# The mask seeding of the transposed scores in the attention phase: full-height matmuls replaced by two 64-row halves, with a new semaphore and new call sites

A Trainium2 kernel in raw Bass, reviewed for correctness before it was run.

## The reference

~~~python
import numpy as np
import jax
import jax.numpy as jnp
def _softmax(x, axis=-1):
    return jax.nn.softmax(x, axis=axis)
def _gelu(x):
    return jax.nn.gelu(x, approximate=True)
def _silu(x):
    return jax.nn.silu(x)
def _sigmoid(x):
    return jax.nn.sigmoid(x)
def _layernorm(x, axis=-1, eps=1e-05):
    m = jnp.mean(x, axis=axis, keepdims=True)
    v = jnp.var(x, axis=axis, keepdims=True)
    return (x - m) / jnp.sqrt(v + eps)
def _scatter_add(tgt, idx, src, axis=0):
    return tgt.at[idx].add(src)
def _segment_sum(src, seg, n):
    return jax.ops.segment_sum(src, seg, n)
kernel_name = 'mk_xattn_ffn_d1_seqx_r4_e6dd6f'
def setup_inputs(seed: int=0):
    np.random.seed(seed)
    _w = jnp.asarray
    def _rec_inputs():
        import jax
        import jax.numpy as jnp
        _rk = jax.random.key(seed)
        x = 7.22e-05 + 1 * jax.random.normal(jax.random.fold_in(_rk, 1), (32, 128, 512), jnp.float32)
        _lenS = 128 - jax.random.randint(jax.random.fold_in(_rk, 7), (32,), 0, max(1, 128 // 4) + 1, jnp.int32)
        _lenS2 = 128 - jax.random.randint(jax.random.fold_in(_rk, 8), (32,), 0, max(1, 128 // 4) + 1, jnp.int32)
        _ctx_2048P = jax.random.normal(jax.random.fold_in(_rk, 12), (32, 16, 512), jnp.float32)
        _ctx_2048c = jax.random.dirichlet(jax.random.fold_in(_rk, 512), 0.3 * jnp.ones((16,), jnp.float32), (32, 128))
        _ctx_2048t = jnp.einsum('bsk,bkd->bsd', _ctx_2048c, _ctx_2048P)
        _ctx_2048t = _ctx_2048t * jax.lax.rsqrt(jnp.mean(jnp.square(_ctx_2048t)) + 1e-12) * 0.953939
        ctx_2048 = 0.00424091 + 1.0017 * (_ctx_2048t + 0.3 * jax.random.normal(jax.random.fold_in(_rk, 612), (32, 128, 512), jnp.float32))
        _validS = jnp.arange(128)[None, :] < _lenS[:, None]
        _validS2 = jnp.arange(128)[None, :] < _lenS2[:, None]
        _causal = jnp.tril(jnp.ones((128, 128), dtype=bool))
        mask_Bx1xSxS_fk0 = jnp.where(jnp.broadcast_to(_validS[:, None, None, :], (32, 1, 128, 128)), -1000000000.0, 0.0).astype(jnp.float32)
        return (x, ctx_2048, mask_Bx1xSxS_fk0)
    x, ctx_2048, mask_Bx1xSxS_fk0 = _rec_inputs()
    def _L0_xattn_setup():
        import jax, jax.numpy as jnp
        import numpy as np
        import math
        B, S, HID, H = (2, 512, 512, 32)
        D = HID // H
        AL = 10
        def _rope_tables(seq_len, dim, dtype):
            inv_freq = 1.0 / 10000.0 ** (np.arange(0, dim, 2, dtype=np.float32) / dim)
            t = np.arange(seq_len, dtype=np.float32)
            freqs = np.outer(t, inv_freq)
            emb = np.concatenate([freqs, freqs], -1)
            return (jnp.asarray(np.cos(emb), dtype), jnp.asarray(np.sin(emb), dtype))
        def _rotate_half(x):
            x1, x2 = jnp.split(x, 2, axis=-1)
            return jnp.concatenate([-x2, x1], axis=-1)
        key = jax.random.key(seed)
        ks = jax.random.split(key, 8)
        hidden_states = jax.random.normal(ks[0], (B, S, HID), dtype=jnp.float32)
        adapter = jax.random.normal(ks[1], (B, AL, HID), dtype=jnp.float32)
        causal = jnp.tril(jnp.ones((S, S), dtype=bool))
        attention_mask = jnp.broadcast_to(jnp.where(causal, 0.0, -1000000000.0).astype(jnp.float32)[None, None], (B, 1, S, S))
        scale = 0.02
        Wq = jax.random.normal(ks[2], (HID, HID), dtype=jnp.float32) * scale
        Wk = jax.random.normal(ks[3], (HID, HID), dtype=jnp.float32) * scale
        Wv = jax.random.normal(ks[4], (HID, HID), dtype=jnp.float32) * scale
        Wo = jax.random.normal(ks[5], (HID, HID), dtype=jnp.float32) * scale
        gate = jax.random.normal(ks[6], (1, H, 1, 1), dtype=jnp.float32) * 0.1
        return {'hidden_states': hidden_states, 'attention_mask': attention_mask, 'adapter': adapter, 'Wq': Wq, 'Wk': Wk, 'Wv': Wv, 'Wo': Wo, 'gate': gate}
    _L0_xattn_all = _L0_xattn_setup()
    _L0_xattn_in = {k: v for k, v in _L0_xattn_all.items() if k in ('Wq', 'Wk', 'Wv', 'Wo', 'gate')}
    del _L0_xattn_all
    def _L0_ffn_setup():
        import jax, jax.numpy as jnp
        import numpy as np
        H = 512
        I = 352
        E = 8
        K = 2
        B, S = (4, 512)
        def _moe(x, router_w, w1, w2):
            b, s, h = x.shape
            xf = x.reshape(-1, h)
            T = xf.shape[0]
            logits = xf @ router_w.T
            topk_vals, topk_idx = jax.lax.top_k(logits, K)
            topk_w = jax.nn.softmax(topk_vals, axis=-1)
            exp_id = topk_idx.reshape(-1)
            exp_w = topk_w.reshape(-1)
            order = jnp.argsort(exp_id)
            x_sorted = xf[order // K]
            counts = jnp.bincount(exp_id, length=E).astype(jnp.int32)
            y1 = jax.lax.ragged_dot(x_sorted, jnp.swapaxes(w1, 1, 2), counts)
            gate, up = jnp.split(y1, 2, axis=-1)
            y_act = jax.nn.silu(gate) * up
            y2 = jax.lax.ragged_dot(y_act, jnp.swapaxes(w2, 1, 2), counts)
            inv = jnp.argsort(order)
            y_pairs = y2[inv] * exp_w[:, None]
            y = y_pairs.reshape(T, K, h).sum(axis=1)
            return y.reshape(b, s, h)
        key = jax.random.key(seed)
        k1, k2, k3, k4 = jax.random.split(key, 4)
        x = jax.random.normal(k1, (B, S, H), dtype=jnp.float32)
        router_w = jax.random.normal(k2, (E, H), dtype=jnp.float32) * 0.02
        w1 = jax.random.normal(k3, (E, 2 * I, H), dtype=jnp.float32) * 0.02
        w2 = jax.random.normal(k4, (E, H, I), dtype=jnp.float32) * 0.02
        return {'x': x, 'router_w': router_w, 'w1': w1, 'w2': w2}
    _L0_ffn_all = _L0_ffn_setup()
    _L0_ffn_in = {k: v for k, v in _L0_ffn_all.items() if k in ('router_w', 'w1', 'w2')}
    del _L0_ffn_all
    return {'x': x, 'ctx_2048': ctx_2048, 'mask_Bx1xSxS_fk0': mask_Bx1xSxS_fk0, 'L0_xattn_Wq': _L0_xattn_in['Wq'], 'L0_xattn_Wk': _L0_xattn_in['Wk'], 'L0_xattn_Wv': _L0_xattn_in['Wv'], 'L0_xattn_Wo': _L0_xattn_in['Wo'], 'L0_xattn_gate': _L0_xattn_in['gate'], 'L0_ffn_router_w': _L0_ffn_in['router_w'], 'L0_ffn_w1': _L0_ffn_in['w1'], 'L0_ffn_w2': _L0_ffn_in['w2']}
def reference(x, ctx_2048, mask_Bx1xSxS_fk0, L0_xattn_Wq, L0_xattn_Wk, L0_xattn_Wv, L0_xattn_Wo, L0_xattn_gate, L0_ffn_router_w, L0_ffn_w1, L0_ffn_w2):
    import jax
    import jax.numpy as jnp
    def _L0_xattn_ref(hidden_states, attention_mask, adapter, Wq, Wk, Wv, Wo, gate):
        import jax, jax.numpy as jnp
        import numpy as np
        import math
        B, S, HID, H = (2, 512, 512, 32)
        D = HID // H
        AL = 10
        def _rope_tables(seq_len, dim, dtype):
            inv_freq = 1.0 / 10000.0 ** (np.arange(0, dim, 2, dtype=np.float32) / dim)
            t = np.arange(seq_len, dtype=np.float32)
            freqs = np.outer(t, inv_freq)
            emb = np.concatenate([freqs, freqs], -1)
            return (jnp.asarray(np.cos(emb), dtype), jnp.asarray(np.sin(emb), dtype))
        def _rotate_half(x):
            x1, x2 = jnp.split(x, 2, axis=-1)
            return jnp.concatenate([-x2, x1], axis=-1)
        bsz, q_len, hid = hidden_states.shape
        n_heads = gate.shape[1]
        head_dim = hid // n_heads
        inv_sqrt_d = 1.0 / math.sqrt(head_dim)
        def split_heads(x, length):
            return x.reshape(bsz, length, n_heads, head_dim).transpose(0, 2, 1, 3)
        q = split_heads(hidden_states @ Wq, q_len)
        k = split_heads(hidden_states @ Wk, q_len)
        v = split_heads(hidden_states @ Wv, q_len)
        cos, sin = _rope_tables(q_len, head_dim, q.dtype)
        q = q * cos + _rotate_half(q) * sin
        k = k * cos + _rotate_half(k) * sin
        scores = jnp.einsum('bhqd,bhkd->bhqk', q, k) * inv_sqrt_d
        scores = scores + attention_mask
        scores = jnp.maximum(scores, jnp.finfo(scores.dtype).min)
        w = jax.nn.softmax(scores.astype(jnp.float32), axis=-1).astype(q.dtype)
        attn_output = jnp.einsum('bhqk,bhkd->bhqd', w, v)
        adapter_len = adapter.shape[1]
        a_k = split_heads(adapter @ Wk, adapter_len)
        a_v = split_heads(adapter @ Wv, adapter_len)
        a_scores = jnp.einsum('bhqd,bhkd->bhqk', q, a_k) * inv_sqrt_d
        a_scores = jnp.tanh(gate) * jax.nn.softmax(a_scores.astype(jnp.float32), axis=-1).astype(q.dtype)
        attn_output = attn_output + jnp.einsum('bhqk,bhkd->bhqd', a_scores, a_v)
        attn_output = attn_output.transpose(0, 2, 1, 3).reshape(bsz, q_len, hid)
        return attn_output @ Wo
    def _L0_ffn_ref(x, router_w, w1, w2):
        import jax, jax.numpy as jnp
        import numpy as np
        H = 512
        I = 352
        E = 8
        K = 2
        B, S = (4, 512)
        def _moe(x, router_w, w1, w2):
            b, s, h = x.shape
            xf = x.reshape(-1, h)
            T = xf.shape[0]
            logits = xf @ router_w.T
            topk_vals, topk_idx = jax.lax.top_k(logits, K)
            topk_w = jax.nn.softmax(topk_vals, axis=-1)
            exp_id = topk_idx.reshape(-1)
            exp_w = topk_w.reshape(-1)
            order = jnp.argsort(exp_id)
            x_sorted = xf[order // K]
            counts = jnp.bincount(exp_id, length=E).astype(jnp.int32)
            y1 = jax.lax.ragged_dot(x_sorted, jnp.swapaxes(w1, 1, 2), counts)
            gate, up = jnp.split(y1, 2, axis=-1)
            y_act = jax.nn.silu(gate) * up
            y2 = jax.lax.ragged_dot(y_act, jnp.swapaxes(w2, 1, 2), counts)
            inv = jnp.argsort(order)
            y_pairs = y2[inv] * exp_w[:, None]
            y = y_pairs.reshape(T, K, h).sum(axis=1)
            return y.reshape(b, s, h)
        return _moe(x, router_w, w1, w2)
    x = x + _L0_xattn_ref(_layernorm(x, axis=-1), mask_Bx1xSxS_fk0, ctx_2048, L0_xattn_Wq, L0_xattn_Wk, L0_xattn_Wv, L0_xattn_Wo, L0_xattn_gate)
    x = x + _L0_ffn_ref(_layernorm(x, axis=-1), L0_ffn_router_w, L0_ffn_w1, L0_ffn_w2)
    return x
_drawn_inputs = setup_inputs
def setup_inputs(seed=0):
    import zlib
    import numpy as np
    out = dict(_drawn_inputs(seed))
    spreads = {}
    factors = {'ctx_2048': 5.567, 'L0_xattn_Wq': 4.652, 'L0_xattn_Wk': 4.655, 'L0_xattn_gate': 4.49}
    for name, (base, spread) in spreads.items():
        noise = np.random.default_rng([zlib.crc32(name.encode()), seed]).standard_normal(out[name].shape)
        drawn = base * np.exp(spread * noise) if base else spread * noise
        out[name] = jnp.asarray(drawn.astype(out[name].dtype))
    for name, factor in factors.items():
        out[name] = (out[name] * factor).astype(out[name].dtype)
    return out
~~~

## The kernel before

This version passed the check below.

Parts that the change does not touch are left out, as marked.

~~~python
from contextlib import ExitStack
import numpy as np
import concourse.bass as bass
from concourse import mybir
F32, F32R, F16 = mybir.dt.float32, mybir.dt.float32r, mybir.dt.float16
BF16, I32, U32 = mybir.dt.bfloat16, mybir.dt.int32, mybir.dt.uint32
ALU, ACT, AX = mybir.AluOpType, mybir.ActivationFunctionType, mybir.AxisListType
P = 128
NB = 32
T = NB * P
D = 512
NC_ = D // P
NH = 32
HD = D // NH
NE = 8
F = 352
FCH = [(0, 128), (128, 128), (256, 96)]
WS = 64.0
YS = 16.0
EPS = 1e-5
PAIRS = NH // 2
GROUPS = NH // 4
VW = HD + 1
VC = 32
LB = 4
SLOTS = 2 * T // P + NE - 1
TAB = 16
TERMS = ((0, 0), (0, 1), (1, 0))
OCTETS = NH // 8
RING = 5
HALVES = ((0, 0), (1, 1), (1, 0), (0, 1))
class Batch:
    def __init__(self, it, off, unroll=2):
        self.it, self.off, self.unroll = it, off, unroll
        self.n = unroll * it + off
        self.par = off % 2
    def shift(self, d):
        return Batch(self.it, self.off + d, self.unroll)
    def use(self, buffers):
        return self.unroll // buffers * self.it + self.off // buffers
class Event:
    def __init__(self, sem, per=1):
        self.sem, self.per = sem, per
    def at(self, batch, k=None):
        value = self.per * batch.n + (self.per if k is None else k)
        return max(value, 0) if isinstance(value, int) else value
class ListRows:
    def __init__(self, sem):
# ... lines 49 to 51 left out
class Loaded:
# ... lines 53 to 56 left out
    def at(self, batch):
        value = 16 * batch.use(len(self.sems)) + 16
        return max(value, 0) if isinstance(value, int) else value
def attention_phase(nc, ctx, dram, keep):
    def sb(name, shape, dt):
        return ctx.enter_context(nc.sbuf_tensor(name, shape, dt))
    def ps(name, shape, dt):
        return ctx.enter_context(nc.psum_tensor(name, shape, dt))
    def ev(name, per=1):
        return Event(keep["semaphores"].enter_context(nc.semaphore(name)), per)
    def ld(name, n):
        return Loaded([keep["semaphores"].enter_context(nc.semaphore(f"{name}{k}")) for k in range(n)])
# ... lines 69 to 73 left out
    wq, wk, wv, wo = wts
    identr = sb("identr", [P, P], F32R)
    ident_bf = sb("ident_bf", [P, P], BF16)
    tri = sb("tri", [P, P], BF16)
# ... lines 78 to 84 left out
    msk = sb("msk", [P, 2, P], F32)
    mskp = sb("mskp", [P, 2, 2, P], F32R)
    stat = sb("stat", [P, 2, 8], F32)
    mv = sb("mv", [P, 2, 4], F32)
# ... lines 89 to 119 left out
    key = sb("key", [P, 2, NE], F32)
    lowest = sb("lowest", [P, 2], F32)
    gap = sb("gap", [P, 4], F32)
    w2nd = sb("w2nd", [P, 1], F32)
    iota8 = sb("iota8", [P, NE], F32)
    ebase = sb("ebase", [P, NE], F32)
    oh = sb("oh", [P, 2, NE], F32)
    sel = sb("sel", [P, NE], BF16)
    unsel = sb("unsel", [P, NE], F32)
    wsel = sb("wsel", [P, NE], F32)
    tok = sb("tok", [P, 2], F32)
    chosen = sb("chosen", [P, 2, NE], F32)
    place = sb("place", [P, 2], F32)
    pos = sb("pos", [P, NE], F32)
    posi = sb("posi", [P, NE], I32)
    row = sb("row", [P, NE, 2], F32)
    st = [ps(f"st{k}", [P, 4, P], F32) for k in range(2)]
    av = [ps(f"av{k}", [P, 4, P], F32) for k in range(2)]
    ma = [ps(f"ma{k}", [P, 512], F32) for k in range(2)]
    md = [ps(f"md{k}", [P, 512], F32) for k in range(2)]
    sm = [bank[:, :].rearrange("p (a n) -> p a n", a=4) for bank in md]
    def half(bank):
        return bank[:, :].bitcast(F16).rearrange("p (a n) -> p a n", a=8)
    x_in, c_in, m_in, w_in = ld("x_in", 2), ld("c_in", 1), ld("m_in", 2), ld("w_in", 1)
    xr_in = ld("xr_in", 2)
    out_st, h2_st = ld("out_st", 1), ld("h2_st", 1)
    list_st, list_held, list_pad = ListRows(ev("list_st").sem), ev("list_held"), ld("list_pad", 1)
    pad_on, pad_c = ev("pad_on"), ev("pad_c")
    const_in, wt_in = ld("const_in", 1), [ld(f"wt_in{k}", 1) for k in range(4)]
    pool_c, dve_c, act_c = ev("pool_c"), ev("dve_c"), ev("act_c")
    iot_d = ev("iot_d")
    wt_hi, wt_lo = ev("wt_hi"), ev("wt_lo")
    x_part = ev("x_part", 2)
    x_ve, x_rs, x_n = (ev(n) for n in ("x_ve", "x_rs", "x_n"))
    x_hi, x_lo, x_tp, x_T = ev("x_hi"), ev("x_lo"), ev("x_tp"), ev("x_T")
    c_hi, c_lo = ev("c_hi"), ev("c_lo")
    ak_p, av_p, q_p, k_p, v_p = (ev(n) for n in ("ak_p", "av_p", "q_p", "k_p", "v_p"))
    ak_hi, ak_lo, av_v, v_v = ev("ak_hi"), ev("ak_lo"), ev("av_v"), ev("v_v")
    q_t1, q_t2, q_r, q_hi, q_lo = (ev(n) for n in ("q_t1", "q_t2", "q_r", "q_hi", "q_lo"))
    k_t1, k_t2, k_r, k_hi, k_lo = (ev(n) for n in ("k_t1", "k_t2", "k_r", "k_hi", "k_lo"))
    m_hi, m_lo = ev("m_hi"), ev("m_lo")
    w_hi, w_lo = ev("w_hi"), ev("w_lo")
    stk_t, stk_o = ev("stk_t", GROUPS), ev("stk_o", GROUPS)
    s_mask = ev("s_mask", GROUPS)
    s_pe = [ev("s_pe_even", GROUPS), ev("s_pe_odd", GROUPS)]
    s_max = [ev("s_max_even", GROUPS), ev("s_max_odd", GROUPS)]
    m_part, mp3, mp_t, m_T = ev("m_part", 4), ev("mp3"), ev("mp_t"), ev("m_T")
    t_pe, p_ex, av_pe, n_o = ev("t_pe", 2 * GROUPS), ev("p_ex", 2 * GROUPS), ev("av_pe", 2 * GROUPS), ev("n_o", 4)
    v_T, v_back = ev("v_T", 4), ev("v_back", 4)
    n_rc, n_rg, n_o2 = (ev(n, 4) for n in ("n_rc", "n_rg", "n_o2"))
    tg_r = sb("tg_r", [P, OCTETS, 2, 4], F32)
    o_hi, o_lo, o_tp, o_T, o_p, x_2 = (ev(n) for n in ("o_hi", "o_lo", "o_tp", "o_T", "o_p", "x_2"))
    h_part = ev("h_part", 2)
    h_ve, h_rs, h_n, h_hi, h_lo = (ev(n) for n in ("h_ve", "h_rs", "h_n", "h_hi", "h_lo"))
    h_tp, h_T, r_p, r_lg = (ev(n) for n in ("h_tp", "h_T", "r_p", "r_lg"))
    r_pick = ev("r_pick", 10)
    r_gap, r_ex, r_weigh = ev("r_gap"), ev("r_ex"), ev("r_weigh", 3)
    r_sel, r_wsel, r_row = (ev(n) for n in ("r_sel", "r_wsel", "r_row"))
    f_p, f_c, f_pos, f_cnt, f_step = ev("f_p"), ev("f_c"), ev("f_pos"), ev("f_cnt"), ev("f_step", 4)
    block = ctx.enter_context(nc.Block())
    A0 = Batch(0, 0)
    def whole(n):
        return isinstance(n.n, int) and n.n == 0
    def walk(eng, step, first, last):
        def near(b, lacks):
            step(b, *(None if d in lacks else b.shift(d) for d in (-2, -1, 1, 2)))
        first(Batch(0, 0))
        for n in range(NB):
            b = Batch(0, n)
            near(b, [d for d in (-2, -1, 1, 2) if not 0 <= n + d < NB])
        last(Batch(0, NB - 1))
    def place_of(n, o):
        k = OCTETS * n.n + o
        return k % RING, Batch(0, (k - RING) // OCTETS), (k - RING) % OCTETS
    def heads(t):
        return t[:, :].rearrange("p (h d) -> p h d", d=HD)
    def twice(t):
        return heads(t).unsqueeze(2).to_broadcast([P, NH, 2, HD])
    def slice_of(n, part):
        return w1s[:, bass.ds(n.n, 1), part, :].rearrange("p a n -> p (a n)")
    def m_bank():
        return md[0][:, :].bitcast(BF16)[:, 0:2 * P].rearrange(
            "p (a n) -> p a n", a=2)
    @block.sync
    def _(sp):
        def load_x(n):
            source = dram["x"](n)
            sp.wait_ge(x_n.sem, x_n.at(n.shift(-2)))
            sp.dma_start(xin[:, n.par, :], source).then_inc(x_in.sem(n), 16)
        def load_residual(n):
            source = dram["x"](n)
            sp.wait_ge(x_2.sem, x_2.at(n.shift(-2)))
            sp.dma_start(xres[:, n.par, :], source).then_inc(xr_in.sem(n), 16)
        def load_c(n):
            source = dram["ctx"](n)
            sp.wait_ge(c_lo.sem, c_lo.at(n.shift(-1)))
            sp.dma_start(cin[:, :], source).then_inc(c_in.sem(n), 16)
        def load_m(n):
            source = dram["mask"](n)
            sp.wait_ge(m_lo.sem, m_lo.at(n.shift(-2)))
            for bank_read in s_max:
                sp.wait_ge(bank_read.sem, bank_read.at(n.shift(-2)))
            sp.dma_start(msk[:, n.par, :], source).then_inc(m_in.sem(n), 16)
        def load_w(n):
            source = dram["w1"](n)
# ... lines 225 to 233 left out
        for k, n in enumerate((0, 1, 2, 3)):
            stage = keep["stage"](n)
            sp.dma_start(stage, dram["w"][n]).then_inc(wt_in[n].sems[0], 16)
            if k == 0:
# ... lines 238 to 240 left out
                sp.dma_start(rope[:, :, :], dram["rope"]).then_inc(const_in.sems[0], 16)
                sp.dma_start(tg[:, :], dram["gate"].to_broadcast([P, NH])).then_inc(const_in.sems[0], 16)
                sp.dma_start(rwf[:, :, :], dram["router"]).then_inc(const_in.sems[0], 16)
        load_w(A0)
# ... lines 245 to 269 left out
    def _(pool):
# ... lines 271 to 341 left out
        def paths_added(n, o):
            gate = tg_r[:, o, :, :].rearrange("p r j -> p (r j)").unsqueeze(2).to_broadcast([P, 8, HD])
            pool.wait_ge(n_o2.sem, n_o2.at(n, o + 1))
            if whole(n) and o == 0:
                pool.wait_ge(act_c.sem, 1)
            pool.tensor_tensor(part2[:, 1, :, :], part2[:, 1, :, :], gate, ALU.mult).then_inc(n_rg.sem, 1)
# ... lines 348 to 363 left out
        def enter_lists(n):
# ... lines 365 to 368 left out
            if whole(n):
                pool.wait_ge(list_pad.sem(n), list_pad.at(n))
            for e in range(NE if whole(n) else 2):
                pool.indirect_dma_start(
                    out=dram["lists"], out_offset=bass.IndirectOffsetOnAxis(ap=posi[:, e:e + 1], axis=0),
# ... lines 374 to 391 left out
    def _(act):
# ... lines 393 to 400 left out
        act.wait_ge(const_in.sem(A0), const_in.at(A0.shift(2)))
        act.activation(tg_r[:, :, :, :], tg[:, :].rearrange("p (o j r) -> p o r j", o=OCTETS, r=2),
                       ACT.Tanh).then_inc(act_c.sem, 1)
        for k, n in enumerate((0, 1, 2, 3)):
# ... lines 405 to 419 left out
        def adapter_values(n):
            act.wait_ge(av_p.sem, av_p.at(n))
            act.wait_ge(av_pe.sem, av_pe.at(n.shift(-2)))
            act.activation(vv[:, n.par, 1, :, 0:HD], heads(ma[1]), ACT.Copy, scale=1 / WS).then_inc(av_v.sem, 1)
        def mask_hi(n):
            act.wait_ge(m_in.sem(n), m_in.at(n))
            act.wait_ge(t_pe.sem, t_pe.at(n.shift(-2)))
            act.activation(mskp[:, n.par, 0, :], msk[:, n.par, :], ACT.Copy).then_inc(m_hi.sem, 1)
        def q_high(n):
            act.wait_ge(q_r.sem, q_r.at(n))
# ... lines 430 to 435 left out
        def own_values(n):
            act.wait_ge(v_p.sem, v_p.at(n))
            act.wait_ge(av_pe.sem, av_pe.at(n.shift(-2)))
            act.activation(vv[:, n.par, 0, :, 0:HD], heads(ma[0]), ACT.Copy, scale=1 / WS).then_inc(v_v.sem, 1)
        def stack_out(n, g):
            slot, past, octet = place_of(n, g // 2)
# ... lines 442 to 446 left out
        def exps(n, u):
            r = u % 2
            act.wait_ge(t_pe.sem, t_pe.at(n, u + 1))
            act.wait_ge(av_pe.sem, av_pe.at(n, u - 1))
            act.activation(pr[:, r, :, :], st[r][:, :, :], ACT.Exp).then_inc(p_ex.sem, 1)
        def values_T(n, o):
            act.wait_ge(av_pe.sem, av_pe.at(n, 4 * o + 4))
# ... lines 454 to 566 left out
    def _(dve):
# ... lines 568 to 571 left out
        def mask_lo(n):
            dve.wait_ge(m_hi.sem, m_hi.at(n))
            dve.tensor_tensor(mskp[:, n.par, 1, :], msk[:, n.par, :], mskp[:, n.par, 0, :].bitcast(F32),
                              ALU.subtract).then_inc(m_lo.sem, 1)
        def x_low(n):
            dve.wait_ge(x_hi.sem, x_hi.at(n))
            dve.tensor_tensor(xcs[:, 1, :], nat[:, :], xcs[:, 0, :], ALU.subtract).then_inc(x_lo.sem, 1)
        def stats_x(n):
            dve.wait_ge(x_in.sem(n), x_in.at(n))
            dve.bn_stats(stat[:, 0, 0:6], xin[:, n.par, :]).then_inc(x_part.sem, 1)
            dve.wait_ge(x_part.sem, x_part.at(n, 1))
            dve.memset(held[:, 0:1], 0.0)
# ... lines 584 to 596 left out
        dve.tensor_copy(ident16[:, :], identf).then_inc(dve_c.sem, 1)
        dve.tensor_copy(identr[:, :], identf).then_inc(dve_c.sem, 1)
        dve.tensor_copy(ident_bf[:, :], identf).then_inc(dve_c.sem, 1)
        for k, n in enumerate((0, 1, 2, 3)):
# ... lines 601 to 641 left out
        def maxima(n, t):
            for k in range(2 * (t % 2), 2 * (t % 2) + 2):
                (path, r), o = HALVES[k], t // 2
                dve.wait_ge(s_pe[r].sem, s_pe[r].at(n, 2 * o + k // 2 + 1))
                if path == 0:
                    dve.tensor_tensor(sm[r][:, :, :], sm[r][:, :, :],
                                      msk[:, n.par, :].unsqueeze(1).to_broadcast([P, 4, P]),
                                      ALU.add).then_inc(s_mask.sem, 1)
                    dve.wait_ge(s_mask.sem, s_mask.at(n, 2 * o + r + 1))
                dve.tensor_reduce(mx[:, 2 * path + r, 4 * o:4 * o + 4], sm[r][:, :, :], AX.X,
                                  ALU.max).then_inc(s_max[r].sem, 1)
        def neg_max(n, b=None):
            for bank_read in s_max:
                dve.wait_ge(bank_read.sem, bank_read.at(n))
            dve.wait_ge(mp_t.sem, mp_t.at(n.shift(-1)))
            rows = mp[:, :, :].rearrange("q a (r k p) -> q (a r) k p", r=2, k=4)
            p3 = [rows[:, :, k, :] for k in range(3)]
            dve.tensor_scalar(p3[0], mx[:, :, :], -1.0, None, ALU.mult).then_inc(m_part.sem, 1)
            dve.wait_ge(m_part.sem, m_part.at(n, 1))
# ... lines 661 to 672 left out
        def normal(n, o):
# ... lines 674 to 679 left out
            dve.tensor_tensor(part2[:, :, :, :], bank[:, :, :, 0:HD],
                              rc[:, :, :].unsqueeze(3).to_broadcast([P, 2, 8, HD]), ALU.mult).then_inc(n_o2.sem, 1)
        def out_low(n):
            dve.wait_ge(o_hi.sem, o_hi.at(n))
            dve.tensor_tensor(ohs[:, 1, :], on[:, :], ohs[:, 0, :], ALU.subtract).then_inc(o_lo.sem, 1)
        def residual(n):
            dve.wait_ge(o_p.sem, o_p.at(n))
            dve.wait_ge(xr_in.sem(n), xr_in.at(n))
            dve.wait_ge(out_st.sem(n.shift(-1)), out_st.at(n.shift(-1)))
            dve.scalar_tensor_tensor(out=x2[:, :], in0=md[1][:, :], scalar=1 / WS, in1=xres[:, n.par, :],
                                     op0=ALU.mult, op1=ALU.add).then_inc(x_2.sem, 1)
            dve.wait_ge(x_2.sem, x_2.at(n))
# ... lines 692 to 738 left out
        def router_weights(n):
            dve.wait_ge(r_ex.sem, r_ex.at(n))
            dve.tensor_scalar(gap[:, 2:3], gap[:, 1:2], 1.0, None, ALU.add).then_inc(r_weigh.sem, 1)
            if whole(n):
# ... lines 743 to 746 left out
                dve.tensor_scalar(wsel[:, :], oh[:, 0, :], gap[:, 3:4], None, ALU.mult).then_inc(r_wsel.sem, 1)
                dve.tensor_copy(row[:, :, :].bitcast(I32)[:, :, 0], tok[:, 0:1].to_broadcast([P, NE]))
                dve.wait_ge(r_weigh.sem, r_weigh.at(n, 3))
                dve.wait_ge(r_wsel.sem, r_wsel.at(n))
                dve.scalar_tensor_tensor(out=row[:, :, 1], in0=oh[:, 1, :], scalar=w2nd[:, :], in1=wsel[:, :],
                                         op0=ALU.mult, op1=ALU.add).then_inc(r_row.sem, 1)
            else:
                dve.wait_ge(list_st.sem, list_st.at(n.shift(-1)))
                dve.tensor_copy(row[:, 0:2, :].bitcast(I32)[:, :, 0],
                                tok[:, 0:1].to_broadcast([P, 2])).then_inc(r_weigh.sem, 1)
                dve.wait_ge(r_weigh.sem, r_weigh.at(n, 2))
                dve.reciprocal(row[:, 0, 1:2], gap[:, 2:3]).then_inc(r_weigh.sem, 1)
                dve.wait_ge(r_weigh.sem, r_weigh.at(n, 3))
                dve.tensor_tensor(row[:, 1, 1:2], gap[:, 1:2], row[:, 0, 1:2], ALU.mult).then_inc(r_row.sem, 1)
        def router_rows(n):
            if whole(n):
# ... lines 763 to 769 left out
                dve.tensor_copy(posi[:, :], pos[:, :]).then_inc(f_pos.sem, 1)
            else:
                dve.tensor_tensor(pos[:, :], pos[:, :], ebase[:, :], ALU.add).then_inc(f_step.sem, 1)
                dve.wait_ge(f_step.sem, f_step.at(n, 1))
                dve.tensor_tensor(chosen[:, :, :], oh[:, :, :], pos[:, :].unsqueeze(1).to_broadcast([P, 2, NE]),
                                  ALU.mult).then_inc(f_step.sem, 1)
                dve.wait_ge(f_step.sem, f_step.at(n, 2))
# ... lines 777 to 781 left out
        def step(b, c, d, n, m):
# ... lines 783 to 820 left out
            if n:
                maxima(n, 6)
                maxima(n, 7)
                neg_max(n, b)
            else:
                normal(b, 3)
        def first(n):
# ... lines 828 to 851 left out
        def experts_slots():
# ... lines 853 to 863 left out
            table(dve.tensor_scalar(steps[:, 0, :], slot[:, 0:T // P], float(P), None, ALU.mult))
            table(dve.tensor_copy(steps[:, 1:NE, :], steps[:, 0:1, :].to_broadcast([P, NE - 1, T // P])))
            table(dve.tensor_tensor(steps[:, :, :], count[:, :].unsqueeze(2).to_broadcast([P, NE, T // P]),
                                    steps[:, :, :], ALU.is_gt))
            table(dve.tensor_reduce(tiles[:, :], steps[:, :, :], AX.X, ALU.add))
            table(dve.tensor_tensor_scan(ends[:, :], tiles[:, :], tiles[:, :], 0.0, ALU.add, ALU.bypass))
            table(dve.tensor_tensor(past[:, :, :], ends[:, :].unsqueeze(1).to_broadcast([P, SLOTS, NE]),
                                    slot[:, :].unsqueeze(2).to_broadcast([P, SLOTS, NE]), ALU.is_le))
            table(dve.tensor_tensor(past2[:, :, :], past[:, :, :],
                                    tiles[:, :].unsqueeze(1).to_broadcast([P, SLOTS, NE]), ALU.mult))
            table(dve.tensor_reduce(ex[:, :], past[:, :, :], AX.X, ALU.add))
            table(dve.tensor_reduce(begin[:, :], past2[:, :, :], AX.X, ALU.add))
# ... lines 876 to 885 left out
    def _(pe):
        def transposes(bank, src):
            for part in range(2):
                for c in range(NC_):
                    i = pe.transpose(half(bank)[:, part * NC_ + c, :], src[:, part, c * P:(c + 1) * P], ident16[:, :])
            return i
        def project(bank, xt, w, cols=D):
# ... lines 893 to 911 left out
            pe.wait_ge(c_lo.sem, c_lo.at(n))
            pe.wait_ge(k_t1.sem, k_t1.at(n))
            pe.wait_ge(k_t2.sem, k_t2.at(n))
            project(ma[1], cT, wk).then_inc(ak_p.sem, 1)
        def v(n):
            pe.wait_ge(stk_o.sem, stk_o.at(n, GROUPS - 1))
            project(ma[0], xT, wv).then_inc(v_p.sem, 1)
        def avp(n):
            pe.wait_ge(stk_o.sem, stk_o.at(n))
            project(ma[1], cT, wv).then_inc(av_p.sem, 1)
        def turn_pairs(src, bank, at, p0, count):
            for p in range(count):
                pair = src[:, 2 * (p0 + p):2 * (p0 + p) + 2, :, :].rearrange("q h a d -> q (h a d)")
                i = pe.transpose(half(bank)[:, at + p, :], pair, ident16[:, :])
            return i
        def stack(n, g):
            if g == 0:
                pe.wait_ge(q_lo.sem, q_lo.at(n))
                pe.wait_ge(k_lo.sem, k_lo.at(n))
                pe.wait_ge(ak_lo.sem, ak_lo.at(n))
                pe.wait_ge(f_cnt.sem, f_cnt.at(n.shift(-3)))
            if g >= 2:
                pe.wait_ge(stk_o.sem, stk_o.at(n, g - 1))
            turn_pairs(qs, ma[g % 2], 0, 2 * g, 2)
            turn_pairs(ks, ma[g % 2], 2, 2 * g, 2)
            turn_pairs(aks, ma[g % 2], 4, 2 * g, 2).then_inc(stk_t.sem, 1)
        def half_scores(n, o, k):
            path, r = HALVES[k]
            slot, rows = place_of(n, o)[0], slice(64 * r, 64 * r + 64)
            pe.wait_ge(stk_o.sem, stk_o.at(n, 2 * o + 2))
            pe.wait_ge(s_max[r].sem, s_max[r].at(n, 2 * o + k // 2))
            if o == 0 and k < 2:
                pe.wait_ge(r_lg.sem, r_lg.at(n.shift(-2)))
            for j in range(4):
                i = pe.matmul(sm[r][:, j, :], qkk[rows, slot, 0, j, :], qkk[rows, slot, 1 + path, j, :],
                              start=True, stop=True)
            i.then_inc(s_pe[r].sem, 1)
        def scores(n, t):
            for k in range(2):
                half_scores(n, t // 2, 2 * (t % 2) + k)
        def max_turn(n):
            pe.wait_ge(mp3.sem, mp3.at(n))
            for path in range(2):
                i = pe.transpose(m_bank()[:, path, :], mp[:, path, :], ident_bf[:, :])
            i.then_inc(mp_t.sem, 1)
        def scores_T(n, w):
            o, path = w // 2, w % 2
            slot = place_of(n, o)[0]
            if w == 0:
                pe.wait_ge(m_T.sem, m_T.at(n))
                pe.wait_ge(m_lo.sem, m_lo.at(n))
                pe.wait_ge(m_hi.sem, m_hi.at(n))
            else:
                pe.wait_ge(p_ex.sem, p_ex.at(n, 2 * w))
            if path == 0:
                for r in range(2):
                    for part in range(2):
                        pe.matmul(st[r][:, :, :], mskp[:, n.par, part, :],
                                  identr[:, :].unsqueeze(1).to_broadcast([P, 4, P]), start=(part == 0), stop=False,
                                  skip_group_check=True)
            for j in range(4):
                for r in range(2):
                    rows = slice(64 * r, 64 * r + 64)
                    pe.matmul(st[r][:, j, :], qkk[rows, slot, 1 + path, j, :], qkk[rows, slot, 0, j, :],
                              start=(path == 1 and j == 0), stop=False, skip_group_check=True)
            for j in range(4):
                for r in range(2):
                    rows, p = slice(64 * r, 64 * r + 64), 4 * o + j
                    i = pe.matmul(st[r][:, j, :], hsel[rows, p:p + 1].to_broadcast([64, P]), mT[rows, path, :],
                                  start=False, stop=(j == 3), skip_group_check=True)
                    if j == 3:
                        i.then_inc(t_pe.sem, 1)
        def values(n, u):
            o, path, r = u // 4, u // 2 % 2, u % 2
            pe.wait_ge(p_ex.sem, p_ex.at(n, u + 1))
            if u == 0:
                pe.wait_ge(av_v.sem, av_v.at(n))
                pe.wait_ge(v_v.sem, v_v.at(n))
            if u % 4 == 0:
                pe.wait_ge(n_o2.sem, n_o2.at(n, u // 4 - 1))
            for j in range(4):
                i = pe.matmul(av[o % 2][VC * j:VC * j + VW, 2 * path + r, :], vv[:, n.par, path, 8 * o + 2 * j + r, :],
                              pr[:, r, j, :], start=True, stop=True)
            i.then_inc(av_pe.sem, 1)
        def values_back(n, o):
            pe.wait_ge(v_T.sem, v_T.at(n, o + 1))
            for k in range(4):
                i = pe.transpose(av[o % 2][:, k, :], avT[:, k, :], identr[:, :].bitcast(F32))
            i.then_inc(v_back.sem, 1)
        def out_turn(n):
            pe.wait_ge(o_hi.sem, o_hi.at(n))
            pe.wait_ge(o_lo.sem, o_lo.at(n))
            transposes(md[0], ohs).then_inc(o_tp.sem, 1)
        def out_project(n):
            pe.wait_ge(o_T.sem, o_T.at(n))
            project(md[1], oT, wo).then_inc(o_p.sem, 1)
        def h_turn(n):
            pe.wait_ge(h_lo.sem, h_lo.at(n))
            pe.wait_ge(h_hi.sem, h_hi.at(n))
            transposes(md[0], ohs).then_inc(h_tp.sem, 1)
        def router(n):
            pe.wait_ge(h_T.sem, h_T.at(n))
            project(md[1], hT, rw, NE).then_inc(r_p.sem, 1)
        def places(n, query_batch=None):
            pe.wait_ge(r_sel.sem, r_sel.at(n))
            pe.wait_ge(f_cnt.sem, f_cnt.at(n.shift(-1)))
            if query_batch:
                pe.wait_ge(q_t1.sem, q_t1.at(query_batch))
                pe.wait_ge(q_t2.sem, q_t2.at(query_batch))
            pe.matmul(ma[0][:, 0:NE], tri[:, :], sel[:, :], start=True, stop=True)
            pe.matmul(ma[0][:, NE:2 * NE], ones[:, :], sel[:, :], start=True, stop=True).then_inc(f_p.sem, 1)
        def step(b, c, d, n, m):
            if n:
                k(n)
            scores_T(b, 0)
            if d:
                out_turn(d)
            if n:
                ak(n)
            values(b, 0)
            values(b, 1)
            scores_T(b, 1)
            if d:
                out_project(d)
            if c:
                places(c, n)
            values(b, 2)
            values(b, 3)
            scores_T(b, 2)
            if n:
                stack(n, 0)
            values(b, 4)
            if n:
                stack(n, 1)
            values(b, 5)
            scores_T(b, 3)
            values_back(b, 0)
            if n:
                stack(n, 2)
            values(b, 6)
            if d:
                h_turn(d)
            if n:
                stack(n, 3)
            values(b, 7)
            if d:
                router(d)
            scores_T(b, 4)
            if n:
                scores(n, 0)
            values(b, 8)
            if n:
                scores(n, 1)
                stack(n, 4)
            values(b, 9)
            scores_T(b, 5)
            if n:
                scores(n, 2)
                stack(n, 5)
            values(b, 10)
            values_back(b, 1)
            if n:
                scores(n, 3)
            values(b, 11)
            scores_T(b, 6)
            if n:
                stack(n, 6)
                scores(n, 4)
            values(b, 12)
            if n:
                stack(n, 7)
                scores(n, 5)
            values(b, 13)
            scores_T(b, 7)
            values_back(b, 2)
            if n:
                v(n)
                scores(n, 6)
            values(b, 14)
            if m:
                x_turn(m)
            values(b, 15)
            if n:
                avp(n)
                scores(n, 7)
            values_back(b, 3)
            if m:
                q(m)
            if n:
                max_turn(n)
        def first(n):
            pe.wait_ge(dve_c.sem, 1)
            x_turn(n)
            wait_weight(1)
            q(n)
            wait_weight(2)
            k(n)
            ak(n)
            for g in range(4):
                stack(n, g)
            for t in range(GROUPS):
                if t in (2, 3, 4, 5):
                    stack(n, t + 2)
                scores(n, t)
            wait_weight(4)
            pe.wait_ge(dve_c.sem, 4)
            v(n)
            x_turn(n.shift(1))
            avp(n)
            q(n.shift(1))
# ... lines 1122 to 1130 left out
def expert_phase(nc, ctx, dram, keep):
    def sb(name, shape, dt):
        return ctx.enter_context(nc.sbuf_tensor(name, shape, dt))
    def ps(name, shape, dt):
        return ctx.enter_context(nc.psum_tensor(name, shape, dt))
    def sem(name):
        return keep["semaphores"].enter_context(nc.semaphore(name))
# ... lines 1138 to 1142 left out
    KF = len(FCH)
# ... lines 1144 to 1172 left out
    def walk(eng, step):
        head = (SLOTS - 1) % LB + LB
        for k in range(head):
            step(Batch(0, k, LB), k == 0, False)
        with eng.Fori(0, (SLOTS - 1 - head) // LB) as it:
            for k in range(LB):
                step(Batch(it, head + k, LB), False, False)
        step(Batch(0, SLOTS - 1, LB), False, True)
    @block.sync
    def _(sp):
# ... lines 1183 to 1192 left out
        def step(s, is_first, is_last):
# ... lines 1194 to 1197 left out
            sp.dma_start(lrow[:, s.off % LB, :], source).then_inc(l_in.sem(s), 16)
            if isinstance(s.n, int) and s.n == 2:
                load_last_w2()
        walk(sp, step)
    @block.gpsimd
    def _(pool):
        def gather(s):
# ... lines 1205 to 1208 left out
            pool.indirect_dma_start(
                out=hg[:, s.par, :, :].rearrange("p a n -> p (a n)"), out_offset=None, in_=dram["h2_rows"],
                in_offset=bass.IndirectOffsetOnAxis(ap=lrow[:, s.off % LB, 0:1].bitcast(I32), axis=0)
            ).then_inc(g_in.sem(s), 16)
# ... lines 1213 to 1233 left out
    def _(act):
        def rows_turned(s):
            act.wait_ge(g_tp.sem, g_tp.at(s))
            act.wait_ge(up_p.sem, up_p.at(s.shift(-2)))
            act.activation(hgT[:, s.par, :, :, :].rearrange("p a c n -> p (a c) n"), px[:, :, :],
                           ACT.Copy).then_inc(g_T.sem, 1)
        for e in range(NE):
# ... lines 1241 to 1245 left out
        def step(s, is_first, is_last):
            act.wait_ge(gate_p.sem, gate_p.at(s))
            act.wait_ge(y_a.sem, y_a.at(s.shift(-1)))
            act.activation(sg[:, :], y1[s.par][0][:, 0:F], ACT.Silu, scale=1 / WS).then_inc(g_silu.sem, 1)
            if not is_last:
                rows_turned(s.shift(1))
# ... lines 1252 to 1258 left out
        def expert_out(s):
            act.wait_ge(y_p.sem, y_p.at(s))
            act.wait_ge(w_row.sem, w_row.at(s))
            act.wait_ge(y_st.sem(s), y_st.at(s.shift(-LB)))
            act.activation(yo[s.off % LB][:, :], y2[s.par][:, :], ACT.Copy, scale=wrow[:, s.par:s.par + 1]
                           ).then_inc(y_o.sem, 1)
        walk(act, step)
    @block.vector
    def _(dve):
# ... lines 1268 to 1273 left out
        def step(s, is_first, is_last):
# ... lines 1275 to 1277 left out
            dve.wait_ge(y_o.sem, y_o.at(s.shift(-2)))
            dve.scalar_tensor_tensor(out=wrow[:, s.par:s.par + 1], in0=lrow[:, s.off % LB, 1:2],
                                     scalar=1 / (WS * YS), in1=valid[:, bass.ds(s.n, 1)],
                                     op0=ALU.mult, op1=ALU.mult).then_inc(w_row.sem, 1)
# ... lines 1282 to 1284 left out
            dve.wait_ge(y_hi.sem, y_hi.at(s.shift(-1)))
            dve.scalar_tensor_tensor(out=ya[:, :], in0=y1[s.par][1][:, 0:F], scalar=YS / WS, in1=sg[:, :],
                                     op0=ALU.mult, op1=ALU.mult).then_inc(y_a.sem, 1)
            dve.wait_ge(y_hi.sem, y_hi.at(s))
            dve.tensor_tensor(yp[:, 1, :], ya[:, :], yp[:, 0, :], ALU.subtract).then_inc(y_lo.sem, 1)
            dve.wait_ge(y_tp.sem, y_tp.at(s))
            dve.wait_ge(y_p.sem, y_p.at(s.shift(-1)))
            for part in range(2):
                dve.tensor_copy(yT[:, part, 0:2, :], py[:, KF * part:KF * part + 2, :])
                i = dve.tensor_copy(yT[0:96, part, 2, :], py[0:96, KF * part + 2, :])
            i.then_inc(y_T.sem, 1)
        walk(dve, step)
    @block.tensor
    def _(pe):
        def turn_rows(s):
            pe.wait_ge(g_in.sem(s), g_in.at(s))
            pe.wait_ge(g_T.sem, g_T.at(s.shift(-1)))
            for part in range(2):
                for c in range(NC_):
                    i = pe.transpose(px[:, part * NC_ + c, :], hg[:, s.par, part, c * P:(c + 1) * P], ident16[:, :])
            i.then_inc(g_tp.sem, 1)
        def inner(s, j, e):
# ... lines 1307 to 1309 left out
            for a, z in TERMS:
                for c in range(NC_):
                    w = w1s[:, bass.ds(e * NC_ + c, 1), z, j * F:(j + 1) * F].rearrange("p a n -> p (a n)")
                    i = pe.matmul(y1[s.par][j][:, 0:F], hgT[:, s.par, a, c, :], w, start=(n == 0), stop=(n == 11))
                    n += 1
            i.then_inc((gate_p, up_p)[j].sem, 1)
        def turn_inner(s):
            pe.wait_ge(y_hi.sem, y_hi.at(s))
            pe.wait_ge(y_lo.sem, y_lo.at(s))
            for part in range(2):
                for k, (f0, fn) in enumerate(FCH):
                    i = pe.transpose(py[0:fn, KF * part + k, :], yp[:, part, f0:f0 + fn], ident16[:, :])
            i.then_inc(y_tp.sem, 1)
        def outer(s, e):
# ... lines 1324 to 1326 left out
            for a, z in TERMS:
                for k, (f0, fn) in enumerate(FCH):
                    w = w2s[0:fn, bass.ds(e, 1), k, z, :].rearrange("p a n -> p (a n)")
                    i = pe.matmul(y2[s.par][:, :], yT[0:fn, a, k, :], w, start=(n == 0), stop=(n == 8))
                    n += 1
            i.then_inc(y_p.sem, 1)
        pe.wait_ge(tab.sem, tab.at(Batch(0, 0), TAB))
        def step(s, is_first, is_last):
# ... lines 1335 to 1344 left out
            if is_first:
                pe.wait_ge(w2_lo.sem, w2_lo.at(Batch(0, 0), 2 * NE))
                pe.wait_ge(w2_hi.sem, w2_hi.at(Batch(0, 0), 2 * NE))
            else:
                outer(d, number(pe, exi, d, NE - 1))
            if is_last:
# ... lines 1351 to 1353 left out
def program(nc, x, ctx, mask, wq, wk, wv, wo, gate, router, w1, w2a, w2b, rope, out):
    def tile(t):
        return lambda n: t[bass.ds(n.n, 1), :, :].rearrange("a p n -> (a p) n")
    h2 = nc.dram_tensor("h2_pairs", [T, 2 * D], F16, kind="Internal").ap()
    lists = nc.dram_tensor("lists", [NE * T, 2], F32, kind="Internal").ap()
    with ExitStack() as both:
        w1s = both.enter_context(nc.sbuf_tensor("w1s", [P, NE * NC_, 2, 2 * F], F16))
        count = both.enter_context(nc.sbuf_tensor("count", [P, NE], F32))
        ident16 = both.enter_context(nc.sbuf_tensor("ident16", [P, P], F16))
        qkv = [both.enter_context(nc.sbuf_tensor(f"w_{n}", [P, NC_, 2, D], F16)) for n in "qkv"]
        w2f = [t[:, :, :, :].rearrange("p c a n -> p (c a n)").bitcast(F32)[:, 0:len(FCH) * D].rearrange(
            "p (c n) -> p c n", n=D) for t in qkv]
        w2_in = [both.enter_context(nc.semaphore(f"w2_in{k}")) for k in range(4)]
        slots, k = [], 0
        wst = both.enter_context(nc.sbuf_tensor("wst", [P, 2 * F], F32))
        for n, dt in ((SLOTS, I32), (SLOTS, F32), (NE, F32), (NE, F32), (SLOTS, F32), (SLOTS, F32),
                      (SLOTS, F32), (SLOTS, F32), (SLOTS, I32), (SLOTS, I32)):
            view = wst[:, k:k + n]
            slots.append(view.bitcast(I32) if dt == I32 else view)
            k += n
        assert k <= 2 * F
        tab = Event(both.enter_context(nc.semaphore("tab")))
        held = both.enter_context(nc.sbuf_tensor("held", [P, 4], F32))
# ... lines 1377 to 1397 left out
def kernel(x, ctx_2048, mask_Bx1xSxS_fk0, L0_xattn_Wq, L0_xattn_Wk, L0_xattn_Wv, L0_xattn_Wo, L0_xattn_gate,
# ... lines 1399 to 1416 left out
    args = [nc.dram_tensor(n, a.shape, mybir.dt.from_np(a.dtype), kind="ExternalInput").ap()
            for n, a in arrays.items()]
    out = nc.dram_tensor("out", (NB, P, D), F32, kind="ExternalOutput").ap()
# ... lines 1420 to 1423 left out
~~~

## The change

The mask is added into the `st` banks by multiplying it with an identity, and half of each 128-row contraction does no useful work for a given query half. The change splits this into K=64 matmuls, so the two banks `st[0]` and `st[1]` can be filled from different row groups of the array at once. The "far" half, whose row group differs from the one the bank's scores use, is issued early in `mask_far`. The new event `m_far` holds the "near" half and the scores until the far half has completed, so that two row tiles never write one bank together.

~~~diff
--- before.py
+++ after.py
@@ -161,8 +161,9 @@
     w_hi, w_lo = ev("w_hi"), ev("w_lo")
     stk_t, stk_o = ev("stk_t", GROUPS), ev("stk_o", GROUPS)
     s_mask = ev("s_mask", GROUPS)
     s_pe = [ev("s_pe_even", GROUPS), ev("s_pe_odd", GROUPS)]
+    m_far = ev("m_far", 2 * OCTETS)
     s_max = [ev("s_max_even", GROUPS), ev("s_max_odd", GROUPS)]
     m_part, mp3, mp_t, m_T = ev("m_part", 4), ev("mp3"), ev("mp_t"), ev("m_T")
     t_pe, p_ex, av_pe, n_o = ev("t_pe", 2 * GROUPS), ev("p_ex", 2 * GROUPS), ev("av_pe", 2 * GROUPS), ev("n_o", 4)
     v_T, v_back = ev("v_T", 4), ev("v_back", 4)
@@ -953,23 +954,34 @@
             pe.wait_ge(mp3.sem, mp3.at(n))
             for path in range(2):
                 i = pe.transpose(m_bank()[:, path, :], mp[:, path, :], ident_bf[:, :])
             i.then_inc(mp_t.sem, 1)
+        def mask_half(n, far):
+            for part in range(2):
+                for r in range(2):
+                    rows = slice(64 * (r ^ far), 64 * (r ^ far) + 64)
+                    i = pe.matmul(st[r][:, :, rows], mskp[rows, n.par, part, :],
+                                  identr[rows, rows].unsqueeze(1).to_broadcast([64, 4, 64]), start=(part == 0),
+                                  stop=False, skip_group_check=True)
+                    if far and part:
+                        i.then_inc(m_far.sem, 1)
+        def mask_far(n, o):
+            if o == 0:
+                pe.wait_ge(m_lo.sem, m_lo.at(n))
+                pe.wait_ge(m_hi.sem, m_hi.at(n))
+            else:
+                pe.wait_ge(p_ex.sem, p_ex.at(n, 4 * o))
+            mask_half(n, 1)
         def scores_T(n, w):
             o, path = w // 2, w % 2
             slot = place_of(n, o)[0]
             if w == 0:
                 pe.wait_ge(m_T.sem, m_T.at(n))
-                pe.wait_ge(m_lo.sem, m_lo.at(n))
-                pe.wait_ge(m_hi.sem, m_hi.at(n))
+            if path == 0:
+                pe.wait_ge(m_far.sem, m_far.at(n, 2 * o + 2))
+                mask_half(n, 0)
             else:
                 pe.wait_ge(p_ex.sem, p_ex.at(n, 2 * w))
-            if path == 0:
-                for r in range(2):
-                    for part in range(2):
-                        pe.matmul(st[r][:, :, :], mskp[:, n.par, part, :],
-                                  identr[:, :].unsqueeze(1).to_broadcast([P, 4, P]), start=(part == 0), stop=False,
-                                  skip_group_check=True)
             for j in range(4):
                 for r in range(2):
                     rows = slice(64 * r, 64 * r + 64)
                     pe.matmul(st[r][:, j, :], qkk[rows, slot, 1 + path, j, :], qkk[rows, slot, 0, j, :],
@@ -1022,8 +1034,9 @@
             pe.matmul(ma[0][:, NE:2 * NE], ones[:, :], sel[:, :], start=True, stop=True).then_inc(f_p.sem, 1)
         def step(b, c, d, n, m):
             if n:
                 k(n)
+            mask_far(b, 0)
             scores_T(b, 0)
             if d:
                 out_turn(d)
             if n:
@@ -1036,8 +1049,9 @@
             if c:
                 places(c, n)
             values(b, 2)
             values(b, 3)
+            mask_far(b, 1)
             scores_T(b, 2)
             if n:
                 stack(n, 0)
             values(b, 4)
@@ -1055,8 +1069,9 @@
                 stack(n, 3)
             values(b, 7)
             if d:
                 router(d)
+            mask_far(b, 2)
             scores_T(b, 4)
             if n:
                 scores(n, 0)
             values(b, 8)
@@ -1072,8 +1087,9 @@
             values_back(b, 1)
             if n:
                 scores(n, 3)
             values(b, 11)
+            mask_far(b, 3)
             scores_T(b, 6)
             if n:
                 stack(n, 6)
                 scores(n, 4)
~~~

## The check

The check is the build for the chip, then a run in the instruction-level simulator with its race detector on. The run must end, and the outputs must be finite and agree with the reference within bounds. The ways it can end:

A. it passes
B. a data race: two accesses to the same memory (SBUF, PSUM or DRAM) that nothing orders, a PSUM bank conflict among them
C. a semaphore race: a wait that different increments can meet, or an increment or clear that is not ordered with a wait and can change what the wait sees
D. deadlock or hang: instructions wait on each other for ever, whether the build finds the cycle, the simulator stops, or the run times out
E. NaN or inf turns up in an output or on the way
F. wrong values: finite, but they differ from the reference by more than the check allows
G. a read of memory that was never written or still holds another tile's data, or an access out of bounds
H. the build refuses the kernel: no space, an operand or instruction that the hardware rules do not allow, or a check of the builder such as low-precision accumulation
I. the chip stops the program with an error

## The review, before the run

**Algebra and shapes: safe.** `st[r][:, :, rows]` receives `mskp[rows].T @ identr[rows, rows]`, which is `mask[q, key]` at `[key, j, q]` for 64 queries. With `rows = 64 * (r ^ far)`, far and near together cover all 128 queries of each bank once. Operands share start partition 0 or 64, and N is 4·64 = 256. Row-tiled F32R has no precedent in the visible code, so a small build risk remains.

**`m_far` counts: safe.** `per` is 2·OCTETS = 8. Each `mask_far` adds 2, on the `part == 1` matmuls of r = 0 and r = 1. The wait `m_far.at(n, 2 * o + 2)` is 8n + 2(o+1), exactly what has been issued. The only incrementer and waiter is PE, in program order, and the far call always precedes. The total is 256.

**Reuse of `st`: safe.** For o > 0, `p_ex.at(n, 4 * o)` covers exps u = 4o−2 and 4o−1, the last readers of both banks. This is the value the old code waited for. For o = 0, the previous step's `values(b, 15)` already waited for all 16 exps. If `x_turn` borrows a bank, `q(m)` should wait for its evacuation before the next step starts; those lines are not shown.

**Row tiles in one bank: safe.** Far uses the opposite row group, and the `m_far` wait separates it from near. Near, the `qkk` matmuls and the `hsel` matmuls of bank r all use rows 64r to 64r+63.

**`mskp`: safe.** `m_lo` and `m_hi` are awaited in `mask_far(n, 0)`. `mask_hi` waits for `t_pe` of batch n−2 before overwriting. The awaited events stay the same and their order barely moves, so no new cycle appears.

**Accumulation flags: the place that deserves the least trust.** `mask_half` uses `start=(part == 0)` and runs twice on each bank. `st[r]` is `[P, 4, P]` F32, which is 4·128·4 = 2048 bytes, exactly one bank. The Trainium skill's PSUM page states that a starting matmul clears the written bits of the whole 2 KiB bank on the quadrants it writes, whichever columns it outputs, and leaves the data alone.

Trace bank 0, octet 0:
- Far part 0 clears the bank and writes columns 64–127 of each j. Far part 1 accumulates there.
- Near part 0 has `start=True` again. It clears all bits, the far columns included, and sets only columns 0–63. Near part 1 accumulates there.
- The path-0 `qkk` matmul writes all 128 columns with `start=False`. Columns 0–63 add to the mask. Columns 64–127 find clear bits and overwrite it.

The far mask is lost for queries 64–127 in `st[0]` and 0–63 in `st[1]`, in every octet and batch. The existing path-1 code relies on the same rule: only j = 0 starts, and j = 1..3 must overwrite stale path-0 data. That version passed, so the simulator models whole-bank clearing. `skip_group_check=True` silences any group-check complaint.

**Numerical effect.** `maxima` still adds `msk`, so `mT` carries the negated masked maximum. This mask puts −1e9 on the valid keys and leaves only the 0 to 32 padding keys. Scores have a standard deviation near 2.1·2.1 ≈ 4.4. Unmasked keys therefore exceed the masked maximum by more than 11 in many of about 65,000 affected rows.

`pr` is a single unsplit operand, and its declaration is not shown. If it is F16, exp above about 11.1 becomes inf. If a batch has length 128, which is likely but not certain over 32 draws, its maximum is about −1e9. Exp then sees about +1e9 and gives inf in any dtype. Inf in numerator and denominator gives NaN after `reciprocal` and multiply. With a wider `pr` and no fully masked batch, the result is finite but badly wrong.

Dropping `start` on the near half would have kept the far bits.

Chances: A 3%, B 4%, C 2%, D 2%, E 63%, F 21%, G 1%, H 3%, I 1%.

Forecast: E

## The result

The version produced NaN or inf.

~~~text
NonfiniteError: dt.float32@st0_set:[[512, 128], [1, 512]]_acted has 32768 nonfinite elements, 50%
~~~

## The repair

A later version passed the same check. Against the failing version:

~~~diff
--- before.py
+++ after.py
@@ -954,19 +954,19 @@
             pe.wait_ge(mp3.sem, mp3.at(n))
             for path in range(2):
                 i = pe.transpose(m_bank()[:, path, :], mp[:, path, :], ident_bf[:, :])
             i.then_inc(mp_t.sem, 1)
         def mask_half(n, far):
             for part in range(2):
                 for r in range(2):
                     rows = slice(64 * (r ^ far), 64 * (r ^ far) + 64)
                     i = pe.matmul(st[r][:, :, rows], mskp[rows, n.par, part, :],
-                                  identr[rows, rows].unsqueeze(1).to_broadcast([64, 4, 64]), start=(part == 0),
+                                  identr[rows, rows].unsqueeze(1).to_broadcast([64, 4, 64]), start=(far == 1 and part == 0),
                                   stop=False, skip_group_check=True)
                     if far and part:
                         i.then_inc(m_far.sem, 1)
         def mask_far(n, o):
             if o == 0:
                 pe.wait_ge(m_lo.sem, m_lo.at(n))
                 pe.wait_ge(m_hi.sem, m_hi.at(n))
             else:
                 pe.wait_ge(p_ex.sem, p_ex.at(n, 4 * o))
~~~

## Why

**The fault.** It lies in `start=(part == 0)` inside `mask_half`, which runs twice on each bank: once from `mask_far` and once from `scores_T` through `mask_half(n, 0)`. Both calls therefore issue a starting matmul.

`st[r]` is `[P, 4, P]` in F32. That is 4·128·4 = 2048 bytes, exactly one bank. The Trainium skill's PSUM page says a starting matmul clears the written bits of the whole 2 KiB bank on the quadrants it writes, not only those of its output columns, and leaves the data in place. The output spans 128 partitions, so all four quadrants are cleared.

For `st[0]`, in one octet:
1. Far, `part == 0`: bits cleared, columns 64–127 of each j written. Far, `part == 1`, adds there.
2. Near, `part == 0`: `start` is true again, so every bit is cleared, including those of columns 64–127. Only columns 0–63 are set. Near, `part == 1`, adds there.
3. The path-0 `qkk` matmuls use `start=(path == 1 and j == 0)`, which is false. Columns 0–63 accumulate onto the mask. Columns 64–127 find clear bits and overwrite it.
4. The `hsel` matmuls add `mT`, built from minus the maximum of the masked scores, because `maxima` still adds `msk`.

Half of `st[0]` thus holds score minus masked maximum with no mask in it.

**The message.** The tool names `st0` and a pattern of 128 by 512, so 65,536 elements. The lost half is 128·4·64 = 32,768 of them, which is the printed count and the printed 50%. The access fits `act.activation(pr[:, r, :, :], st[r][:, :, :], ACT.Exp)` with r = 0, after path 0.

Every element of that half being nonfinite points to a batch whose length is 128. There all keys carry −1e9, the masked maximum is about −1e9, and the unmasked sum is about +1e9. Its exponential overflows float32. In a batch with padding keys, those keys have mask 0 and would give exponentials of at most about 1, so the half could not be nonfinite throughout.

**The repair.** The one changed expression is `start=(far == 1 and part == 0)`. The far half now opens the bank alone. The near half's first matmul finds clear bits in its own columns and overwrites stale data there, leaving the far bits set. The `qkk` and `hsel` matmuls then add over all 128 columns. This restores the mask sum, so it cures the fault. The later version passed the same check.

The order this relies on, far before near, was already there: both are PE instructions in program order, and `pe.wait_ge(m_far.sem, m_far.at(n, 2 * o + 2))` stands between them. The new event, its counts, the call sites of `mask_far` and the `p_ex` wait are unchanged by the repair and have nothing to do with the failure. `skip_group_check=True` is also unchanged.

**Not settled.** The message does not print the batch, the octet, which elements are nonfinite, or whether they are inf or NaN. The declaration of `pr` is not shown. That the batch was fully masked is inferred from the count, and no run isolated it.

## On a chip

Yes: the Trainium skill's PSUM page gives this bank-wide clearing as measured on trn2, and says the result is wrong numbers with no error. The same columns would lose their mask on a chip. By the code's arithmetic a fully masked batch would overflow in the exponential, and the other batches would let masked keys into the softmax; this was not run on hardware.

## The review in hindsight

The review was right in cause and letter. The deciding step was sizing `st[r]` as exactly one bank and then following the written bits through far, near and `qkk`: "It clears all bits, the far columns included, and sets only columns 0–63." It also closed the question of whether the simulator models this, by noting that the existing path-1 code, where only j = 0 starts, needs the same rule and had passed.

The choice between E and F was carried by the numerical part. The review considered a narrow `pr` and a fully masked batch. The exact 50% count fits the second, which overflows "in any dtype". The later NaN from the reciprocal was not needed, since the message names `st0` with the suffix `_acted`, which fits the exponential that reads it. Its closing remark, "Dropping `start` on the near half would have kept the far bits", is the repair that later passed.

## What to carry to other kernels

When one accumulating matmul is split into several that fill disjoint columns of one PSUM bank, write down which matmul starts and trace the written bits of the whole bank, because a start clears bits far beyond its own output. In each round of accumulation whose groups are open at once on one bank and quadrant, check that only the first matmul issued there starts; on trn2 a later group whose columns no matmul has written since that start finds clear bits and overwrites. Follow the bits on to the matmuls after the split, since the loss appears when a later matmul without a start writes the cleared columns.
